# A change to a kernel

A Trainium2 kernel in raw Bass. Each change is traced through the code before it is run; then its result is given, and at the end why.

## The inputs

The reference program's inputs, by name, type and shape:

~~~text
x: float32 [8, 1024, 128]
adj: int32 [8, 1024, 1024]
L0_gnn_W: float32 [128, 128]
L0_gnn_a: float32 [256, 1]
L0_ffn_gamma: float32 [128]
L0_ffn_beta: float32 [128]
L0_ffn_Wr: float32 [128, 8]
L0_ffn_br: float32 [8]
L0_ffn_W1: float32 [8, 128, 256]
L0_ffn_b1: float32 [8, 256]
L0_ffn_W2: float32 [8, 256, 128]
L0_ffn_b2: float32 [8, 128]
L1_gnn_a0: float32 [128]
L1_gnn_a1: float32 [128]
L1_gnn_a2: float32 [128]
L1_gnn_a3: float32 [128]
L1_ffn_Wr: float32 [128, 8]
L1_ffn_br: float32 [8]
L1_ffn_W1: float32 [8, 128, 128]
L1_ffn_b1: float32 [8, 128]
L1_ffn_g1: float32 [8, 128]
L1_ffn_be1: float32 [8, 128]
L1_ffn_m1: float32 [8, 128]
L1_ffn_v1: float32 [8, 128]
L1_ffn_W2: float32 [8, 128, 128]
L1_ffn_b2: float32 [8, 128]
L1_ffn_g2: float32 [8, 128]
L1_ffn_be2: float32 [8, 128]
L1_ffn_m2: float32 [8, 128]
L1_ffn_v2: float32 [8, 128]
L1_ffn_Wo: float32 [8, 128, 128]
L1_ffn_bo: float32 [8, 128]
~~~

## The kernel

This version passes the check below. Parts that the changes do not touch are left out, as marked.

~~~python
from contextlib import ExitStack
from itertools import accumulate
import concourse.bass as bass
from concourse import mybir
F32 = mybir.dt.float32
BF16 = mybir.dt.bfloat16
I32 = mybir.dt.int32
ALU = mybir.AluOpType
ACT = mybir.ActivationFunctionType
AX_X = mybir.AxisListType.X
P = 128
HALF = 512
# ... lines 13 to 27 left out
    def end(self, turns):
        assert self.n == self.per, (self.n, self.per)
        self.base, self.n = self.start + turns * self.per, 0
def wait(eng, sem, value):
    if not isinstance(value, int) or value > 0:
        eng.wait_ge(sem, value)
def reached(n, k):
    return not isinstance(n, int) or n >= k
def program(nc, x, adj, p, out):
    B, N, D = x.shape
    NT = N // P
    E = p["L0_ffn_W1"].shape[0]
    HID = p["L0_ffn_W1"].shape[2]
    HC = HID // P
    assert D == P and N == 2 * HALF and HID == 2 * P and E * HID == 2 * N and E * P == N and N == NT * P
    with ExitStack() as whole:
        sems = []
        def sem(name):
            sems.append(name)
            return whole.enter_context(nc.semaphore(name))
        def sb(name, shape, dt=F32, ctx=whole):
            return ctx.enter_context(nc.sbuf_tensor(name, shape, dt))
        X = sb("X", [P, B * N])
# ... lines 51 to 58 stand in the diff
        order = sb("order", [P, E])
        WIDE = P + 2 + E
        Wg = sb("Wg", [P, WIDE])
        gb = sb("gb", [P, 2])
        W1 = sb("W1", [P, E * HID])
        W2 = sb("W2", [P, E * HC * P])
        Wr0 = sb("Wr0", [P, E])
        br0 = sb("br0", [P, E])
        b20 = sb("b20", [P, E * P])
        V1 = sb("V1", [P, E * P])
        V2 = sb("V2", [P, E * P])
        Vo = sb("Vo", [P, E * P])
        Wr1 = sb("Wr1", [P, E])
        br1 = sb("br1", [P, E])
        bo1 = sb("bo1", [E, P])
        names = ([("L0_ffn_b1", E * HC), ("L0_ffn_gamma", 1), ("L0_ffn_beta", 1)]
                 + [(f"L1_gnn_a{k}", 1) for k in range(4)]
                 + [(f"L1_ffn_{n}", E) for n in ("b1", "g1", "be1", "m1", "v1", "b2", "g2", "be2", "m2", "v2")])
        at, R = {}, 0
        for n, rows in names:
            at[n] = R
            R += rows
        prow = sb("prow", [R, P])
# ... lines 82 to 102 left out
            src = p[n]
            if n == "L0_ffn_b1":
                src = src.rearrange("e (c h) -> (e c) h", h=P)
            elif k == 1:
                src = src.rearrange("(o h) -> o h", o=1)
            loads.append((prow[at[n]:at[n] + k, :], src))
        with ExitStack() as ctx:
            A12 = sb("A12", [P, 2 * P], ctx=ctx)
            products = sb("products", [P, P], ctx=ctx)
            gat_loaded, cstep = sem("gat_loaded"), sem("const_step")
            block = ctx.enter_context(nc.Block())
            @block.sync
            def _(sp):
                sp.dma_start(X[:, 0:N].rearrange("p (t d) -> p t d", t=NT),
                             x[0].rearrange("(t p) d -> p t d", p=P)).then_inc(x_first, 16)
                sp.dma_start(Wg[:, 0:P], p["L0_gnn_W"]).then_inc(gat_loaded, 16)
                sp.dma_start(A12[:, :], p["L0_gnn_a"].rearrange("k o -> o k").to_broadcast([P, 2 * P])
                             ).then_inc(gat_loaded, 16)
                sp.dma_start(Wr0[:, :], p["L0_ffn_Wr"]).then_inc(gat_loaded, 16)
                sp.dma_start(br0[:, :], p["L0_ffn_br"].rearrange("(o e) -> o e", o=1).to_broadcast([P, E])
                             ).then_inc(gat_loaded, 16)
                for k, n in enumerate(("gamma", "beta")):
                    sp.dma_start(gb[:, k:k + 1], p[f"L0_ffn_{n}"].rearrange("(h o) -> h o", o=1)).then_inc(gat_loaded, 16)
# ... lines 126 to 132 stand in the diff
                    c.next()
                pool.wait_ge(cstep, c.now())
                for tile, fill in ((ident, 1.0), (identb, 1.0), (blockI, BLOCKED)):
# ... lines 136 to 142 stand in the diff
                    pool.wait_ge(cstep, c.next())
            @block.vector
            def _(dve):
                dve.wait_ge(gat_loaded, 96)
                nc.vector.tensor_scalar(Wg[:, P + 2:WIDE], Wr0[:, :], gb[:, 0:1], None, ALU.mult).then_inc(gat_loaded, 1)
                for k in range(2):
                    nc.vector.tensor_tensor_reduce(products[:, :], Wg[:, 0:P], A12[:, k * P:(k + 1) * P], 1.0, 0.0, ALU.mult,
                                                   ALU.add, Wg[:, P + k:P + k + 1]).then_inc(gat_loaded, 1)
                    dve.wait_ge(gat_loaded, 98 + k)
        def hold(eng, s, value):
            eng.wait_ge(s, value)
            eng.sem_inc(held, 1)
        def ln_stats(dve, b, ST, MV, stepsem, step, mv_ready):
            for t in range(NT):
                i = nc.vector.bn_stats(ST[:, t, :], X[:, bass.ds(b * N + t * P, P)])
            i.then_inc(stepsem, 1)
            hold(dve, stepsem, step.next())
            for t in range(NT):
                i = nc.vector.bn_aggr(MV[:, t, :], ST[:, t, :])
            i.then_inc(mv_ready, 1)
        def ln_root(pool, b, MV, RS, stepsem, step, mv_ready, rs_ready):
            pool.wait_ge(mv_ready, b + 1)
            nc.gpsimd.tensor_tensor(RS[:, 0, :], MV[:, :, 1], eps8, ALU.add).then_inc(stepsem, 1)
# ... lines 166 to 181 left out
        SEATS = B * N + BLOCK
        SPARE = E * SEATS
        sorted_x = nc.dram_tensor("sorted_x", [E * SEATS + BLOCK, P], F32).ap()
        sorted_y = nc.dram_tensor("sorted_y", [NB * BLOCK, P], F32).ap()
        assert P % E == 0 and P // E * BLOCK >= B * N
        zero = sb("zero", [P, BLOCK])
        sent, tail_rows = [sem(f"b_sent{q}") for q in range(2)], sem("b_tail_rows")
        SENT_LOW, SENT_ALL = (B // 2 - 1) * EACH, B // 2 * EACH
        XTN = sb("XTN", [P, B * N])
        FT = sb("FT", [P, N])
        early = sem("early")
        yb_stored = [sem(f"bb_yb_stored{q}") for q in range(2)]
        a0 = pcol[:, at["L1_gnn_a0"]:at["L1_gnn_a0"] + 1]
        mask0 = XTN[:, 0:2 * N].bitcast(BF16)
        x0t, x0ta = XTN[:, 2 * N:3 * N], XTN[:, 3 * N:4 * N]
        y0, y1 = (XTN[:, n * N:(n + 2) * N].rearrange("p (k d) -> p k d", d=P) for n in (6, 4))
        EARLY, RING = 12, 8
        TAKEN, TO_READY, UNTIL_READY = 5, 10, 11
        with ExitStack() as ctx:
            def tile(name, shape, dt=F32):
                return sb(name, shape, dt, ctx)
            ADJ = XTN[:, :].bitcast(I32).rearrange("p (t n) -> p t n", t=NT)
            HELD = NT * N // 2
# ... lines 205 to 211 stand in the diff
            XN, XNT = FT, tile("XNT", [P, N])
            H = tile("H", [P, 2, NT, WIDE])
# ... lines 214 to 220 stand in the diff
            EL, XR = Vo, [V1, V2]
            XG, STD = tile("XG", [P, 3, NT, E]), tile("STD", [P, NT])
            LG, Q, OH1, OH2, L2, SEAT = (tile(n, [P, NT, E]) for n in ("LG", "Q", "OH1", "OH2", "L2", "SEAT"))
            m1, m2, k1, dd, ex, s1 = (tile(n, [P, NT]) for n in ("m1", "m2", "k1", "dd", "ex", "s1"))
# ... lines 225 to 231 stand in the diff
            pf, ef, used, got, rel = (tile(n, [P, 1]) for n in ("pf", "ef", "used", "got", "rel"))
            ubf, below = tile("ubf", [P, 1], BF16), tile("below", [P, E], BF16)
            taken, rest = tile("taken", [P, 1]), tile("rest", [P, 1])
            within, upto_k = tile("within", [P, 2]), tile("upto_k", [1, 2])
            stored_by, until, UNTIL = tile("stored_by", [1, 2, NB + 1]), tile("until", [1, 2, 2]), tile("UNTIL", [1, 4], I32)
            pick8, full = tile("pick8", [P, E]), tile("full", [P, 1])
            jrow, dest = tile("jrow", [P, 1]), tile("dest", [P, 1])
            tail, koff, kspare = tile("tail", [1, E], I32), tile("koff", [1, NB]), tile("kspare", [1, NB])
            var, half, diff, prod = (tile(n, [P, 2 * E]) for n in ("bn_var", "bn_half", "bn_diff", "bn_prod"))
            lcol, lone = tile("lcol", [P, 1]), tile("lone", [1, 1])
            T = [ctx.enter_context(nc.psum_tensor(f"T{i}", [P, N], F32)) for i in range(2)]
            O = ctx.enter_context(nc.psum_tensor("O", [P, N], F32))
            M = [ctx.enter_context(nc.psum_tensor(f"M{i}", [P, HALF], F32)) for i in range(2)]
            F1T = M[1][:, :].bitcast(BF16)
            mv_ready, xn_ready, dstep, pstep, kept, looked, spread_ready, xr_ready = (sem("a_" + n) for n in (
                "mv_ready", "xn_ready", "dve_step", "pool_step", "kept", "looked", "spread_ready", "xr_ready"))
            xnt_ps, xnt_ready, elt_ps, x_added = ([sem(f"a_{n}{h}") for h in range(2)] for n in (
                "xnt_ps", "xnt_ready", "elt_ps", "x_added"))
            h_ps, h_ready = ([sem(f"a_{n}{k}") for k in range(3)] for n in ("h_ps", "h_ready"))
            root_ready, g_ps, g_ready, f2_ready, f1t_ps, f1r_ready, nm_ready, t_ready, r4_ready, y_ready, pr_ready = (
                sem("a_" + n) for n in ("root_ready", "g_ps", "g_ready", "f2_ready", "f1t_ps", "f1r_ready", "nm_ready", "t_ready", "r4_ready",
                                        "y_ready", "pr_ready"))
            hs_ready, pv_done, ex_ready, el_ready = (sem("a_" + n) for n in ("hs_ready", "pv_done", "ex_ready", "el_ready"))
# ... lines 255 to 273 left out
            bN, bU, bY = ([t[:, h * HALF:(h + 1) * HALF] for h in range(2)] for t in (T[0], T[1], O))
# ... lines 275 to 383 left out
            def _(pool):
                g_ = nc.gpsimd
                steps, consts = Count(), Count()
                def op(f, *a, **k):
                    f(*a, **k).then_inc(cstep, 1)
                    pool.wait_ge(cstep, consts.next())
                def norm(b):
                    pool.wait_ge(mv_ready, b + 1)
                    g_.tensor_tensor(ROOT[:, b % 2, :], SPREAD[:, b % 2, :], half8, ALU.pow).then_inc(pstep, 1)
# ... lines 393 to 395 left out
                    for t in range(NT):
                        i = g_.tensor_scalar(XN[:, t * P:(t + 1) * P], rows(b, t), LESS[:, b % 2, t:t + 1], ROOT[:, b % 2, t:t + 1],
                                            ALU.add, ALU.mult)
                    i.then_inc(xn_ready, 1)
                def root_r(b):
                    pool.wait_ge(spread_ready, b + 1)
                    g_.tensor_tensor(ROOT_R[:, b % 2, :], SPREAD_R[:, b % 2, :], half8, ALU.pow).then_inc(root_ready, 1)
                def norm_r(b):
                    pool.wait_ge(root_ready, b + 1)
                    if b >= 2:
                        pool.wait_ge(sent[b % 2], b // 2 * EACH)
                    for t in range(NT):
                        i = g_.tensor_scalar(XR[b % 2][:, t * P:(t + 1) * P], rows(b, t), LESS_R[:, b % 2, t:t + 1],
                                            ROOT_R[:, b % 2, t:t + 1], ALU.add, ALU.mult)
                    i.then_inc(xr_ready, 1)
                def send(b, kts):
                    for kt in kts:
                        if kt == 0:
                            pool.wait_ge(xr_ready, b + 1)
                            pool.wait_ge(at_ready, b + 1)
                        t = kt % NT
                        g_.indirect_dma_start(sorted_x, bass.IndirectOffsetOnAxis(ap=AT_I[b % 2][:, kt:kt + 1], axis=0),
                                             XR[b % 2][:, t * P:(t + 1) * P], None).then_inc(sent[b % 2], 16)
                g_.memset(XNT[:, 0:P], 1.0 / P).then_inc(g_ready, 1)
                norm(0)
# ... lines 421 to 427 stand in the diff
                op(g_.iota, ik[:, :], [[1, NB]], base=0, channel_multiplier=0)
                g_.tensor_copy(pf[:, :], ip[:, :]).then_inc(masks, 1)
                g_.tensor_copy(kth[:, :], ik[:, :]).then_inc(masks, 1)
                for g in range(G):
                    b, c = g // NT, g % NT
                    sending = b - 2 - (c == 0)
                    if sending == LAST - 2:
                        pool.wait_ge(t_ready, g + 1)
                        if c <= NT // 2:
                            send(sending, range(4 * c - 4, 4 * c))
                    elif sending >= 0:
                        pool.wait_ge(t_ready, g + 1)
                        k = (c - 1) % NT
                        send(sending, (2 * k, 2 * k + 1))
                    if c == 1 and b + 2 < B:
                        norm(b + 2)
                    if c == 5 and b >= 1:
                        root_r(b - 1)
                        norm_r(b - 1)
                    if c == 7 and b == 1:
                        pool.wait_ge(half_ready, 1)
                        pool.wait_ge(var_ready, 2)
                        g_.tensor_tensor(var[:, :], var[:, :], half[:, :], ALU.pow).then_inc(half_ready, 1)
                def send_pair(b, k):
                    send(b, (2 * k, 2 * k + 1))
                def gather(b, t):
                    for k in range(2):
                        col = b * 2 * NT + k * NT + t
                        g_.indirect_dma_start((y0, y1)[b][:, k * NT + t, :], None, sorted_y,
# ... lines 457 to 474 left out
                g_.tensor_tensor(RS0[:, 0, :], MV0[:, :, 1], eps8, ALU.add).then_inc(x0_done, 1)
                pool.wait_ge(x0_done, X0_MEANS + 1)
                g_.tensor_tensor(RS0[:, 1, :], RS0[:, 0, :], half8, ALU.pow).then_inc(x0_done, 1)
# ... lines 478 to 486 left out
            def _(pe):
                def turn_x(b, h):
# ... lines 489 to 494 left out
                    elif b >= 1:
                        pe.wait_ge(f1r_ready, b)
                        if b == 3:
                            pe.wait_ge(pcol_step, 2)
                    for t in range(4 * h, 4 * h + 4):
                        i = pe.transpose(M[h][:, t % 4 * P:(t % 4 + 1) * P], XN[:, t * P:(t + 1) * P], ident[:, :])
# ... lines 501 to 512 left out
                def turn_f1(b):
# ... lines 514 to 516 left out
                    for t in range(NT):
                        i = pe.transpose(F1T[0:3, t * P:(t + 1) * P], F3[:, t, :], identb[:, :])
                    i.then_inc(f1t_ps, 1)
                def turn_el(b, h):
# ... lines 521 to 529 left out
                    for t in range(4 * h, 4 * h + 4):
                        i = pe.transpose(M[h][:, t % 4 * P:(t % 4 + 1) * P], EL[:, t * P:(t + 1) * P], ident[:, :])
# ... lines 532 to 534 left out
                    for t in tiles:
                        i = pe.matmul(M[0][:, t * E:(t + 1) * E], EL[:, t * P:(t + 1) * P], Wg[:, P + 2:WIDE], start=True, stop=True)
                    if tiles[-1] == NT - 1:
                        i.then_inc(lg_ps, 1)
                def rank(b):
                    pe.wait_ge(ch_ready, b + 1)
                    RK = M[0]
                    pe.matmul(RK[:, 0:(NT + 1) * E], before[:, :], CH[:, :, :], start=True, stop=False)
                    for t in range(NT):
                        later = NT - t
                        i = pe.matmul(RK[:, (t + 1) * E:(NT + 1) * E].rearrange("p (l e) -> p l e", e=E), ones[:, :],
                                      CH[:, t:t + 1, :].to_broadcast([P, later, E]), start=False, stop=(t == NT - 1))
                    i.then_inc(rk_ps, 1)
                def logits(g):
                    b, c = g // NT, g % NT
                    if c == 0:
                        pe.wait_ge(f1r_ready, b + 1)
                    if g >= 2:
                        pe.wait_ge(y_ready, g - 1)
                    t = T[g % 2]
                    for h in range(2):
                        for r in range(4 * h, 4 * h + 4):
                            if c == 0:
# ... lines 558 to 564 stand in the diff
                    b, c = g // NT, g % NT
                    pe.wait_ge(hs_ready, g + 1)
                    for h in halves:
# ... lines 568 to 574 stand in the diff
                pe.matmul(M[0][:, 0:E], XNT[:, 0:P], Wg[:, P + 2:WIDE], start=True, stop=True)
                pe.matmul(M[0][:, E:2 * E], XNT[:, P:2 * P], Wr0[:, :], start=True, stop=True).then_inc(g_ps, 1)
                pe.wait_ge(g_ready, 3)
                for h in range(2):
                    turn_x(0, h)
                for k in range(3):
                    project(0, k)
                turn_f1(0)
                for g in range(G):
                    b, c = g // NT, g % NT
                    logits(g)
                    if c == 1 and b < LAST:
                        for h in range(2):
                            turn_x(b + 1, h)
                    if c == 2 and b < LAST:
                        for k in range(2):
                            project(b + 1, k)
                    if c == 3 and b < LAST:
                        project(b + 1, 2)
                    if c == 4 and b >= 1:
                        for h in range(2):
                            turn_el(b - 1, h)
                    if c == 5 and b >= 1:
# ... lines 598 to 600 left out
                    if c == 7 and b == 1:
                        pe.wait_ge(f1r_ready, 3)
                        pe.wait_ge(par_loaded, 16 * len(loads))
                        pe.transpose(M[1][:, 0:R], prow[:, :], ident[0:R, 0:R]).then_inc(pcol_step, 1)
# ... lines 605 to 609 left out
                    if b == LAST and c == 1:
                        pe.wait_ge(table_step, 1)
                        pe.matmul(M[1][:, 0:1], before[:, :], ubf[:, :], start=True, stop=True).then_inc(table_step, 1)
# ... lines 613 to 620 left out
                def turn(k):
# ... lines 622 to 624 left out
                    for t in range(4):
                        j = pe.transpose(bN[k % 2][:, t * P:(t + 1) * P], XB[:, k % 3, t, :], ident[:, :])
# ... lines 627 to 651 left out
                def turn_x0(h):
                    pe.wait_ge(x0_done, X0_NORM)
                    pe.wait_ge(table_step, TO_READY)
                    for t in range(4 * h, 4 * h + 4):
                        j = pe.transpose(XP[h][:, t % 4 * P:(t % 4 + 1) * P], FT[:, t * P:(t + 1) * P], ident[:, :])
                    j.then_inc(x0_done, 1)
                def turn_largest():
                    pe.wait_ge(x_added[1], B)
                    pe.wait_ge(largest_step, 1)
                    pe.transpose(PL[0:1, 0:P], lcol[:, :], ident[:, :]).then_inc(largest_step, 1)
                def rank_blocks():
                    pe.wait_ge(table_step, TAKEN + 1)
                    pe.matmul(TB[:, 0:1], before[:, :], ubf[:, :], start=True, stop=True)
                    pe.matmul(TB[:, 1:1 + E], ones[:, :], below[:, :], start=True, stop=True).then_inc(table_step, 1)
# ... lines 666 to 700 left out
            def _(act):
# ... lines 702 to 736 left out
                def grown(b):
                    if b >= 1:
                        act.wait_ge(lg_ps, b)
                    for h in range(2):
                        act.wait_ge(pv_done, 2 * (b + 1) * NT - 1 + h)
                        nc.scalar.activation(EL[:, h * HALF:(h + 1) * HALF], O[:, h * HALF:(h + 1) * HALF], ACT.Exp,
# ... lines 743 to 835 left out
            def _(dve):
                step = Count()
                v = nc.vector
                def op(f, *a, **k):
                    f(*a, **k).then_inc(dstep, 1)
                    dve.wait_ge(dstep, step.next())
# ... lines 842 to 866 left out
                        dve.wait_ge(x_added[h], b + 1)
                    moments(b)
                    if b >= 2:
                        dve.wait_ge(xr_ready, b - 1)
                    v.tensor_scalar(LESS_R[:, b % 2, :], MV[:, :, 0], -1.0, None, ALU.mult)
                    v.tensor_scalar(SPREAD_R[:, b % 2, :], MV[:, :, 1], 1.0 + EPS, EPS * EPS, ALU.mult, ALU.add
                                    ).then_inc(spread_ready, 1)
                def parts(b):
                    for k in range(3):
                        dve.wait_ge(h_ready[k], b + 1)
                    if b >= 1:
                        dve.wait_ge(f1t_ps, b)
                    q = b % 2
                    op(v.tensor_copy, F3[:, :, 0], H[:, q, :, P])
                    op(v.tensor_tensor, FR[:, :], H[:, q, :, P], F3[:, :, 0], ALU.subtract)
                    op(v.tensor_copy, F3[:, :, 1], FR[:, :])
                    v.tensor_tensor(F3[:, :, 2], FR[:, :], F3[:, :, 1], ALU.subtract)
                    if b >= 2:
                        dve.wait_ge(r4_ready, (b - 1) * NT)
                    v.tensor_scalar(F2[:, q, :], H[:, q, :, P + 1], 4.0, None, ALU.mult).then_inc(f2_ready, 1)
                    op(v.tensor_tensor, STD[:, :], SPREAD[:, q, :], ROOT[:, q, :], ALU.mult)
                    v.tensor_tensor(XG[:, b % 3, :, :], H[:, q, :, P + 2:WIDE], wide(STD[:, :]), ALU.mult)
                def copy_f1(b):
# ... lines 890 to 896 stand in the diff
                        dve.wait_ge(pv_done, 2 * (g - 3))
                    v.tensor_tensor_reduce(Y[:, g % 4, :], T[g % 2][:, :], R4[:, g % 2, :], -SLOPE, 3.0e38, ALU.add,
                                           ALU.min, NMX[:, g % 4:g % 4 + 1]).then_inc(y_ready, 1)
                def share(g):
                    b, c = g // NT, g % NT
                    dve.wait_ge(pr_ready, g + 1)
                    op(v.reciprocal, RZ[:, g % 4:g % 4 + 1], Z[:, g % 4:g % 4 + 1])
                    if g >= 3:
                        dve.wait_ge(pv_done, 2 * (g - 2))
                    v.tensor_scalar(HS[:, g % 3, :], H[:, b % 2, c, 0:P], RZ[:, g % 4:g % 4 + 1], None, ALU.mult
                                    ).then_inc(hs_ready, 1)
                def elu(b):
                    for h in range(2):
                        dve.wait_ge(ex_ready, 2 * b + h + 1)
                        el = EL[:, h * HALF:(h + 1) * HALF]
                        v.scalar_tensor_tensor(out=el, in0=el, scalar=1.0, in1=O[:, h * HALF:(h + 1) * HALF], op0=ALU.min,
                                               op1=ALU.max).then_inc(el_ready, 1)
                def add(b):
                    for h in range(2):
                        dve.wait_ge(elt_ps[h], b + 1)
                        xb = X[:, b * N + h * HALF:b * N + (h + 1) * HALF]
                        v.scalar_tensor_tensor(out=xb, in0=M[h][:, :], scalar=-1.0, in1=xb, op0=ALU.add,
                                               op1=ALU.add).then_inc(x_added[h], 1)
# ... lines 920 to 963 left out
                def block_rows():
                    dve.wait_ge(masks, 2)
                    op(v.tensor_reduce, mine[:, :], ident[:, :].rearrange("p (j e) -> p e j", e=E), AX_X, ALU.add)
# ... lines 967 to 1027 left out
                        op(v.tensor_scalar, stored_by[:, b, 0:NB], kth[0:1, :], upto_k[:, b:b + 1], 16.0, ALU.is_lt, ALU.mult)
                    op(v.tensor_reduce, until[:, :, :], stored_by[:, :, :].rearrange("p b (k q) -> p b q k", q=2), AX_X, ALU.add)
                    v.tensor_copy(UNTIL[:, :], until[:, :, :].rearrange("p b q -> p (b q)")).then_inc(table_step, 1)
                def largest():
                    dve.wait_ge(largest_step, 2)
                    op(v.tensor_reduce, lone[:, :], PL[0:1, 0:P], AX_X, ALU.max)
                    v.tensor_scalar(flag[:, :], lone[:, :], 0.0, None, ALU.is_gt)
                def col(n):
                    return pcol[:, at[f"L1_ffn_{n}"]:at[f"L1_ffn_{n}"] + E]
                def variances():
                    dve.wait_ge(pcol_step, 1)
                    v.tensor_copy(pcol[:, :], M[1][:, 0:R]).then_inc(pcol_step, 1)
                    dve.wait_ge(pcol_step, 2)
                    for k in range(2):
                        v.tensor_scalar(var[:, k * E:(k + 1) * E], col(f"v{k + 1}"), BN_EPS, None, ALU.add).then_inc(var_ready, 1)
                def batch_norms():
                    dve.wait_ge(half_ready, 2)
                    for k in range(2):
                        u, w = diff[:, k * E:(k + 1) * E], prod[:, k * E:(k + 1) * E]
                        s, t = bn[:, 2 * k * E:(2 * k + 1) * E], bn[:, (2 * k + 1) * E:(2 * k + 2) * E]
                        op(v.tensor_tensor, u, col(f"b{k + 1}"), col(f"m{k + 1}"), ALU.subtract)
                        op(v.tensor_tensor, s, col(f"g{k + 1}"), var[:, k * E:(k + 1) * E], ALU.mult)
                        op(v.tensor_tensor, w, u, s, ALU.mult)
# ... lines 1051 to 1057 stand in the diff
                v.memset(stored_by[:, :, :], 0.0)
                dve.wait_ge(x_first, 16)
                stats(0)
                dve.wait_ge(g_ps, 1)
                v.tensor_tensor(Wg[:, P + 2:WIDE], Wg[:, P + 2:WIDE], M[0][:, 0:E], ALU.subtract)
                v.tensor_tensor(br0[:, :], br0[:, :], M[0][:, E:2 * E], ALU.add).then_inc(g_ready, 1)
                for t in range(NT):
                    convert(0, t)
                dve.wait_ge(x_second, 16)
                stats(1)
                parts(0)
                copy_f1(0)
                for g in range(G):
                    b, c = g // NT, g % NT
                    if c == 3 and b >= 1:
                        elu(b - 1)
                    shift(g)
                    if g >= 1:
                        share(g - 1)
                    if c == 0 and b >= 2:
                        seat(b - 2)
                        if b == LAST:
                            full_blocks()
# ... lines 1081 to 1230 left out
        def edge_attention(kinds, ctx, pre):
            def tile(name, shape, dt=F32):
                return sb(pre + name, shape, dt, ctx)
# ... lines 1234 to 1248 left out
            O = ctx.enter_context(nc.psum_tensor(pre + "O", [P, HALF], F32))
            M = ctx.enter_context(nc.psum_tensor(pre + "M", [P, HALF], F32))
# ... lines 1251 to 1317 left out
            def _(pe):
                def turn_x(b, h, second=False):
# ... lines 1320 to 1324 left out
                    for t in range(4):
                        i = pe.transpose(M[:, t * P:(t + 1) * P], XN[:, bass.ts(4 * h + t, P)], ident[:, :])
                    i.then_inc(xt_ps, 1)
                def turn_next(b, h, turned):
# ... lines 1329 to 1333 left out
                    for t in range(4):
                        i = pe.transpose(M[:, t * P:(t + 1) * P], XNN[:, bass.ts(4 * h + t, P)], ident[:, :])
                    i.then_inc(nt_ps, 1)
                def scores(b, r):
                    g = b * NT + r
                    hold(pe, made, g + 1)
                    for k in range(K):
# ... lines 1341 to 1343 left out
                        for h in range(2):
                            pe.matmul(t[:, h * HALF:(h + 1) * HALF], AK[:, r % 2, k, :],
                                      XT[:, bass.ds((b % 2) * N + h * HALF, HALF)], start=True, stop=False)
                            i = pe.matmul(t[:, h * HALF:(h + 1) * HALF], blockI[:, :], NK[:, r % 2, k, h * HALF:(h + 1) * HALF],
                                          start=False, stop=True)
                        i.then_inc(t_ready, 1)
                def turn_p(b, r):
                    pe.wait_ge(pr_ready, b * NT + r + 1)
                    for h in range(2):
                        wait(pe, tp_read[h], b * NT + r)
                        for c in range(4):
                            i = pe.transpose(TP[h][:, c * P:(c + 1) * P], PR[:, r % 2, (4 * h + c) * P:(4 * h + c + 1) * P],
                                             ident[:, :])
                        i.then_inc(tp_ps[h], 1)
                def attend(b, r):
# ... lines 1359 to 1361 left out
                    for h in range(2):
                        hold(pe, tp_read[h], b * NT + r + 1)
                        for c in range(4 * h, 4 * h + 4):
                            i = pe.matmul(O[:, 0:P], PT[:, r % 2, c * P:(c + 1) * P], XB[:, bass.ds((b % 2) * N + c * P, P)],
# ... lines 1366 to 1448 left out
            def _(dve):
# ... lines 1450 to 1486 left out
                def add(b, r):
# ... lines 1488 to 1492 left out
                    nc.vector.scalar_tensor_tensor(out=xb, in0=O[:, 0:P], scalar=RZ[:, r % 2:r % 2 + 1], in1=xb,
# ... lines 1494 to 1551 left out
        def one_kind(ctx):
            def tile(name, shape, dt=F32):
                return sb("f_" + name, shape, dt, ctx)
# ... lines 1555 to 1565 left out
            O = ctx.enter_context(nc.psum_tensor("f_O", [P, HALF], F32))
            M = ctx.enter_context(nc.psum_tensor("f_M", [P, HALF], F32))
# ... lines 1568 to 1656 left out
            def _(pe):
                def turn(use):
# ... lines 1659 to 1662 left out
                    for t in range(4 * h, 4 * h + 4):
                        src = XNN[:, t * P:(t + 1) * P] if kind == "n" else xn(b)[:, t * P:(t + 1) * P]
                        i = pe.transpose(M[:, t % 4 * P:(t % 4 + 1) * P], src, ident[:, :])
                    i.then_inc(m_ps, 1)
                def scores(g):
# ... lines 1668 to 1672 left out
                    for h in range(2):
# ... lines 1674 to 1679 left out
                        i = pe.matmul(T[g % 2][:, h * HALF:(h + 1) * HALF], identb[:, :], mask(g)[:, h * HALF:(h + 1) * HALF],
                                      start=False, stop=True)
                    i.then_inc(t_ready, 1)
                def turn_p(g):
                    pe.wait_ge(pr_ready, g + 1)
                    for h in range(2):
                        if g >= 1:
                            pe.wait_ge(pt_ready[h], g)
                        for c in range(4 * h, 4 * h + 4):
                            i = pe.transpose(TP[h][:, c % 4 * P:(c % 4 + 1) * P], Y[:, g % 3, c * P:(c + 1) * P], ident[:, :])
                        i.then_inc(tp_ps[h], 1)
                def attend(g):
# ... lines 1692 to 1694 left out
                    for h in range(2):
                        pe.wait_ge(pt_ready[h], g + 1)
                        for c in range(4 * h, 4 * h + 4):
                            i = pe.matmul(O[:, 0:P], PT[:, g % 2, c * P:(c + 1) * P], xn(b)[:, c * P:(c + 1) * P],
# ... lines 1699 to 1758 left out
            def _(dve):
# ... lines 1760 to 1770 left out
                def add(g):
# ... lines 1772 to 1776 left out
                    v.scalar_tensor_tensor(out=xb, in0=O[:, 0:P], scalar=RZ[:, g % RING:g % RING + 1], in1=xb, op0=ALU.mult,
# ... lines 1778 to 1852 left out
                    if g >= 2:
                        add(g - 2)
                    if 3 <= g < LAST * NT + 3:
                        stats_next(g - 3)
                    if 4 <= g < LAST * NT + 4:
                        mean_next(g - 4)
                    prepare(g // NT, g % NT)
                    if g >= NT and g % NT == 5:
                        norm_next(g // NT - 1)
                add(G - 2)
                add(G - 1)
        several = nc.values_load(flag[:, :], min_val=0, max_val=1)
        with nc.If(several > 0):
            with ExitStack() as ctx:
                edge_attention(4, ctx, "g_")
        with nc.Else():
            with ExitStack() as ctx:
                one_kind(ctx)
        with ExitStack() as ctx:
            def tile(name, shape, dt=F32):
                return sb(name, shape, dt, ctx)
            S, G, LAST = 2 * E, 2 * E * B, B - 1
            AGO = 20
# ... lines 1876 to 1882 stand in the diff
            XNN = b20
            U1, U2, Y, M = ([ctx.enter_context(nc.psum_tensor(f"e{n}{i}", [P, HALF], F32)) for i in range(2)]
                            for n in ("U1", "U2", "Y", "M"))
            W3T = Y[1][:, :].bitcast(BF16)
            (dstep, mv_ready, rs_ready, xn_ready, m_ps, m_read, lg_ps, lg_ready, ex_ready, w_ready, w3t_ps, wt3_ready, bc_ps,
             bc_read) = (sem("d_" + n) for n in (
                 "dve_step", "mv_ready", "rs_ready", "xn_ready", "m_ps", "m_read", "lg_ps", "lg_ready", "ex_ready", "w_ready",
                 "w3t_ps", "wt3_ready", "bc_ps", "bc_read"))
            u1_ready, h1_ready, u2_ready, h2_ready, gw_ready, y_mm, bias_added = (sem("e_" + n) for n in (
                "u1_ready", "h1_ready", "u2_ready", "h2_ready", "gw_ready", "y_mm", "bias_added"))
            x_added, stored = ([sem(f"e_{n}{h}") for h in range(2)] for n in ("x_added", "stored"))
            def h2(j):
                k = j % AGO
                if k < AGO - 8:
                    return H2[:, k, :]
                k -= AGO - 8
                return (W1, W2)[k // 4][:, k % 4 * HALF:(k % 4 + 1) * HALF]
            def x_half(j):
                b, q = j // S, j // E % 2
                return X[:, b * N + q * HALF:b * N + (q + 1) * HALF]
            block = ctx.enter_context(nc.Block())
            @block.sync
            def _(sp):
# ... lines 1906 to 1919 left out
            def _(pe):
# ... lines 1921 to 1942 left out
                def turn_x(h):
                    pe.wait_ge(xn_ready, h + 1)
                    for t in range(4 * h, 4 * h + 4):
                        i = pe.transpose(M[h][:, t % 4 * P:(t % 4 + 1) * P], XNN[:, t * P:(t + 1) * P], ident[:, :])
# ... lines 1947 to 1957 left out
                def turn_w():
                    pe.wait_ge(w_ready, 1)
                    for t in range(NT):
                        i = pe.transpose(W3T[0:3 * E, t * P:(t + 1) * P], W3[:, t, :], identb[:, :])
                    i.then_inc(w3t_ps, 1)
                    for h in range(2):
                        for t in range(4):
                            i = pe.transpose(M[h][0:E, t * P:(t + 1) * P], W8[:, 4 * h + t, :], ident[:, :])
                        i.then_inc(m_ps, 1)
                def spread(k):
                    if k == 0:
                        pe.wait_ge(wt3_ready, 1)
# ... lines 1970 to 1972 left out
                    pe.matmul(Y[k % 2][:, :], pick[:, e * P:(e + 1) * P], WT3[:, q * HALF:(q + 1) * HALF], start=True, stop=True
                              ).then_inc(bc_ps, 1)
                def bias():
                    for h in range(2):
                        pe.wait_ge(m_read, 3 + h)
                        for t in range(4):
                            i = pe.matmul(M[h][:, t * P:(t + 1) * P], WT8[:, (4 * h + t) * P:(4 * h + t + 1) * P], bo1[:, :],
# ... lines 1980 to 2028 left out
            def _(dve):
                step = Count()
                v = nc.vector
                def op(f, *a, **k):
                    f(*a, **k).then_inc(dstep, 1)
                    dve.wait_ge(dstep, step.next())
# ... lines 2035 to 2046 left out
                        i = v.tensor_scalar(XNN[:, t * P:(t + 1) * P], X[:, LAST * N + t * P:LAST * N + (t + 1) * P],
                                            MV[:, t, 0:1], RS[:, 1, t:t + 1], ALU.subtract, ALU.mult)
                        if t % 4 == 3:
                            i.then_inc(xn_ready, 1)
                    for h in range(2):
                        dve.wait_ge(m_ps, h + 1)
                        v.tensor_copy(XTN[:, LAST * N + h * HALF:LAST * N + (h + 1) * HALF], M[h][:, :]).then_inc(m_read, 1)
                def shares():
                    dve.wait_ge(lg_ps, 1)
                    op(v.scalar_tensor_tensor, out=LG[:, :, :], in0=Y[0][:, 0:NT * E].rearrange("p (t e) -> p t e", e=E),
                       scalar=1.0 / B, in1=br1[:, :].unsqueeze(1).to_broadcast([P, NT, E]), op0=ALU.mult, op1=ALU.add)
                    op(v.tensor_reduce, mx[:, :], LG[:, :, :], AX_X, ALU.max)
                    v.tensor_tensor(LG[:, :, :], LG[:, :, :], wide(mx), ALU.subtract).then_inc(lg_ready, 1)
                    dve.wait_ge(ex_ready, 1)
                    op(v.tensor_reduce, sm[:, :], EX[:, :, :], AX_X, ALU.add)
                    op(v.reciprocal, rs[:, :], sm[:, :])
                    op(v.tensor_tensor, W8[:, :, :], EX[:, :, :], wide(rs), ALU.mult)
                    op(v.tensor_copy, W3[:, :, 0:E], W8[:, :, :])
                    op(v.tensor_tensor, WR[:, :, :], W8[:, :, :], W3[:, :, 0:E], ALU.subtract)
                    op(v.tensor_copy, W3[:, :, E:2 * E], WR[:, :, :])
                    v.tensor_tensor(W3[:, :, 2 * E:3 * E], WR[:, :, :], W3[:, :, E:2 * E], ALU.subtract).then_inc(w_ready, 1)
                def copy_spread(k):
                    dve.wait_ge(bc_ps, k + 1)
                    q, e = k // E, k % E
# ... lines 2071 to 2077 stand in the diff
                    for k in range(6):
                        copy_spread(k)
                    for h in range(2):
                        dve.wait_ge(m_ps, 5 + h)
                        v.tensor_copy(BIAS[:, h * HALF:(h + 1) * HALF], M[h][:, :]).then_inc(m_read, 1)
                    for k in range(6, S):
                        copy_spread(k)
                def weight(j):
                    q, e = j // E % 2, j % E
                    if j == 0:
                        dve.wait_ge(bc_read, S)
                    dve.wait_ge(h2_ready, j + 1)
                    if j >= 2:
                        dve.wait_ge(y_mm, j - 1)
                    v.tensor_tensor(GW[:, j % 2, :], h2(j), WBC[:, e, q * HALF:(q + 1) * HALF], ALU.mult).then_inc(gw_ready, 1)
                def add_bias(j):
                    if j == 0:
                        dve.wait_ge(m_read, 6)
                    v.tensor_tensor(x_half(j), x_half(j), BIAS[:, j // E % 2 * HALF:(j // E % 2 + 1) * HALF], ALU.add
                                    ).then_inc(bias_added, 1)
                def add(j):
# ... lines 2099 to 2104 stand in the diff
                for j in range(G + 4):
                    if j < G:
                        weight(j)
                    if j < G and j % E == 5:
                        add_bias(j - 5)
                    if j >= 11 and j % E == 3:
                        add(j - 11)
_PARAMS = (["L0_gnn_W", "L0_gnn_a"] + [f"L0_ffn_{n}" for n in ("gamma", "beta", "Wr", "br", "W1", "b1", "W2", "b2")]
           + [f"L1_gnn_a{k}" for k in range(4)]
           + [f"L1_ffn_{n}" for n in ("Wr", "br", "W1", "b1", "g1", "be1", "m1", "v1", "W2", "b2", "g2", "be2", "m2", "v2",
                                      "Wo", "bo")])
def kernel(**inputs):
    import numpy as np
    import concourse.bacc as bacc
    from concourse.bass_utils import run_bass_kernel_spmd
    nc = bacc.Bacc("TRN2", target_bir_lowering=False, num_devices=1)
    arrays, given = {}, {}
    for name in ["x", "adj"] + _PARAMS:
        a = np.ascontiguousarray(inputs[name])
        arrays[f"in_{name}"] = a
        given[name] = nc.dram_tensor(f"in_{name}", a.shape, mybir.dt.from_np(a.dtype), kind="ExternalInput").ap()
    x, adj = given.pop("x"), given.pop("adj")
    out = nc.dram_tensor("out_x", x.shape, F32, kind="ExternalOutput").ap()
    program(nc, x, adj, given, out)
    return run_bass_kernel_spmd(nc, [arrays], core_ids=[0]).results[0]["out_x"]
~~~

## The check

Each version is built for the chip and then run in the instruction-level simulator with its race detector on. The run must end, and the outputs must be finite and agree with the reference within bounds. A version can fail by a data race, a semaphore race, a deadlock, NaN or inf, wrong values, a read of memory that it has not written, or a refusal by the build. The simulator fills memory that was never written with NaN and refuses most reads of bytes that still belong to an earlier tile.

## Change 1, to the kernel above

~~~diff
--- before.py
+++ after.py
@@ -51,8 +51,8 @@
         ident = sb("ident", [P, P])
         identb = sb("identb", [P, P], BF16)
         blockI = sb("blockI", [P, P], BF16)
-        ones3 = sb("ones3", [3, P], BF16)
-        pick = sb("pick", [3 * E, E * P], BF16)
+        ones = sb("ones", [P, P], BF16)
+        pick = sb("pick", [P, E * P], BF16)
         minus_half = sb("minus_half", [P, B * NT])
         eps_all = sb("eps_all", [P, B * NT])
         half8, eps8 = minus_half[:, 0:NT], eps_all[:, 0:NT]
@@ -126,7 +126,7 @@
             @block.gpsimd
             def _(pool):
                 c = Count()
-                for tile, value in ((ident, 0.0), (identb, 0.0), (blockI, 0.0), (pick, 0.0), (ones3, 1.0),
+                for tile, value in ((ident, 0.0), (identb, 0.0), (blockI, 0.0), (pick, 0.0), (ones, 1.0),
                                     (minus_half, -0.5), (eps_all, EPS), (minus1, -1.0),
                                     *((order[:, e:e + 1], float(E - e)) for e in range(E))):
                     nc.gpsimd.memset(tile[:, :], value).then_inc(cstep, 1)
@@ -136,7 +136,7 @@
                     nc.gpsimd.affine_select(out=tile[:, :], in_=tile[:, :], compare_op=ALU.not_equal, fill=fill,
                                             base=0, pattern=[[-1, P]], channel_multiplier=1).then_inc(cstep, 1)
                     c.next()
-                v = pick[:, :].rearrange("r (e m) -> r e m", e=E)
+                v = pick[0:3 * E, :].rearrange("r (e m) -> r e m", e=E)
                 for k in range(3):
                     nc.gpsimd.affine_select(out=v, in_=v, compare_op=ALU.not_equal, fill=1.0, base=-k * E,
                                             pattern=[[-1, E], [0, P]], channel_multiplier=1).then_inc(cstep, 1)
@@ -205,7 +205,7 @@
             NMW = tile("NMW", [P, 2 * HELD])
             NM = NMW[:, :].bitcast(BF16).rearrange("p (q t n) -> p q t n", q=2, t=NT)
             seen = tile("seen", [P, 2, N], BF16)
-            one_row = tile("one_row", [1, HALF], BF16)
+            one_row = tile("one_row", [P, HALF], BF16)
             ST, MV = tile("ST", [P, NT, 6]), tile("MV", [P, NT, 2])
             LESS, SPREAD, ROOT, LESS_R, SPREAD_R, ROOT_R = (tile(n, [P, 2, NT]) for n in (
                 "LESS", "SPREAD", "ROOT", "LESS_R", "SPREAD_R", "ROOT_R"))
@@ -214,7 +214,7 @@
             F2 = tile("F2", [P, 2, NT])
             F3 = tile("F3", [P, NT, 3], BF16)
             FR = tile("FR", [P, NT])
-            F1R = tile("F1R", [3, 2, N], BF16)
+            F1R = tile("F1R", [P, 2, N], BF16)
             R4, Y = tile("R4", [P, 2, N]), tile("Y", [P, 4, N])
             NMX, Z, RZ = (tile(n, [P, 4]) for n in ("NMX", "Z", "RZ"))
             HS = tile("HS", [P, 3, P])
@@ -225,7 +225,7 @@
             CH = tile("CH", [P, NT + 1, E], BF16)
             NEXT = tile("NEXT", [P, E])
             AT = tile("AT", [P, 2, NT])
-            before, ones = tile("before", [P, P], BF16), tile("ones", [P, P], BF16)
+            before = tile("before", [P, P], BF16)
             mine, upto = tile("mine", [P, E]), tile("upto", [P, E])
             ip, ik = tile("ip", [P, 1], I32), tile("ik", [P, NB], I32)
             rowno, kth, hot = tile("rowno", [P, 1]), tile("kth", [P, NB]), tile("hot", [P, NB])
@@ -421,7 +421,6 @@
                 norm(1)
                 g_.memset(zero[:, :], 0.0).then_inc(zero_ready, 1)
                 g_.memset(half[:, :], -0.5).then_inc(half_ready, 1)
-                op(g_.memset, ones[:, :], 1.0)
                 g_.affine_select(out=before[:, :], in_=ones[:, :], compare_op=ALU.is_gt, fill=0.0, base=0,
                                 pattern=[[1, P]], channel_multiplier=-1).then_inc(before_ready, 1)
                 op(g_.iota, ip[:, :], [[0, 1]], base=0, channel_multiplier=1)
@@ -558,7 +557,7 @@
                                 pe.wait_ge(nm_ready, b * NT + r + 1)
                             pe.matmul(t[:, r * P:(r + 1) * P], NM[:, b % 2, r, c * P:(c + 1) * P],
                                       identb[:, :], start=(r % 4 == 0), stop=False)
-                        i = pe.matmul(t[:, h * HALF:(h + 1) * HALF], ones3[:, :], F1R[:, b % 2, h * HALF:(h + 1) * HALF],
+                        i = pe.matmul(t[:, h * HALF:(h + 1) * HALF], ones[:, :], F1R[:, b % 2, h * HALF:(h + 1) * HALF],
                                       start=False, stop=True)
                     i.then_inc(t_ready, 1)
                 def attend(g, halves=(0, 1)):
@@ -568,7 +567,7 @@
                         if c == 0:
                             if b >= 1:
                                 pe.wait_ge(el_ready, 2 * b - 1 + h)
-                            pe.matmul(O[:, h * HALF:(h + 1) * HALF], ones3[0:1, :], one_row[:, :], start=True, stop=False)
+                            pe.matmul(O[:, h * HALF:(h + 1) * HALF], ones[:, :], one_row[:, :], start=True, stop=False)
                         pe.matmul(O[:, h * HALF:(h + 1) * HALF], HS[:, g % 3, :], Y[:, g % 4, h * HALF:(h + 1) * HALF],
                                   start=False, stop=(c == NT - 1)).then_inc(pv_done, 1)
                 pe.wait_ge(g_ready, 2)
@@ -890,7 +889,7 @@
                     dve.wait_ge(f1t_ps, b + 1)
                     if b >= 2:
                         dve.wait_ge(t_ready, (b - 1) * NT)
-                    v.tensor_copy(F1R[:, b % 2, :], F1T[0:3, 0:N]).then_inc(f1r_ready, 1)
+                    v.tensor_copy(F1R[0:3, b % 2, :], F1T[0:3, 0:N]).then_inc(f1r_ready, 1)
                 def shift(g):
                     dve.wait_ge(r4_ready, g + 1)
                     if g >= 4:
@@ -1051,7 +1050,9 @@
                         v.tensor_tensor(t, w, col(f"be{k + 1}"), ALU.add)
                 dve.wait_ge(g_ready, 1)
                 v.tensor_scalar(XNT[:, P:2 * P], XNT[:, 0:P], gb[:, 1:2], float(P), ALU.mult, ALU.mult).then_inc(g_ready, 1)
-                v.memset(one_row[:, :], 1.0)
+                v.memset(F1R[:, :, :], 0.0)
+                v.memset(one_row[:, :], 0.0)
+                v.memset(one_row[0:1, :], 1.0)
                 for e in range(E):
                     v.memset(NEXT[:, e:e + 1], float(e * SEATS))
                 v.memset(CH[:, :, :], 0.0)
@@ -1876,7 +1877,7 @@
             BIAS, WBC = tile("BIAS", [P, N]), tile("WBC", [P, E, N])
             LG, EX, W8, WR = (tile("d" + n, [P, NT, E]) for n in ("LG", "EX", "W8", "WR"))
             mx, sm, rs = (tile("d" + n, [P, NT]) for n in ("mx", "sm", "rs"))
-            W3, WT3, WT8 = tile("dW3", [P, NT, 3 * E], BF16), tile("dWT3", [3 * E, N], BF16), tile("dWT8", [E, N])
+            W3, WT3, WT8 = tile("dW3", [P, NT, 3 * E], BF16), tile("dWT3", [P, N], BF16), tile("dWT8", [E, N])
             ST, MV, RS = tile("dST", [P, NT, 6]), tile("dMV", [P, NT, 2]), tile("dRS", [P, 2, NT])
             H1, GW = (tile(n, [P, 2, HALF]) for n in ("H1", "dGW"))
             H2 = tile("H2", [P, AGO - 8, HALF])
@@ -2071,7 +2072,7 @@
                     v.tensor_copy(WBC[:, e, q * HALF:(q + 1) * HALF], Y[k % 2][:, :]).then_inc(bc_read, 1)
                 def copy_shares():
                     dve.wait_ge(w3t_ps, 1)
-                    v.tensor_copy(WT3[:, :], W3T[0:3 * E, 0:N]).then_inc(wt3_ready, 1)
+                    v.tensor_copy(WT3[0:3 * E, :], W3T[0:3 * E, 0:N]).then_inc(wt3_ready, 1)
                     for h in range(2):
                         dve.wait_ge(m_ps, 3 + h)
                         v.tensor_copy(WT8[:, h * HALF:(h + 1) * HALF], M[h][0:E, :]).then_inc(m_read, 1)
@@ -2099,6 +2100,7 @@
                     dve.wait_ge(bias_added, j // E + 1)
                     dve.wait_ge(y_mm, j + E)
                     v.tensor_tensor(x_half(j), Y[j // E % 2][:, :], x_half(j), ALU.add).then_inc(x_added[j // E % 2], 1)
+                v.memset(WT3[:, :], 0.0)
                 last_norm()
                 shares()
                 copy_shares()
~~~

### Trace

1. The diff, in order.
   - `ones3` [3,P] becomes `ones` [P,P], BF16, in the outer scope. `pick` grows from 3*E = 24 rows to 128.
   - The constants loop fills `ones` instead of `ones3`.
   - The affine_select view becomes `pick[0:3 * E, :]`.
   - `one_row` grows from 1 to 128 rows, and `F1R` from 3 to 128.
   - The local `ones` is dropped, and `op(g_.memset, ones...)` with it.
   - `logits` and `attend` take `ones[:, :]` as the stationary operand, contracting over 128 rows.
   - `copy_f1` writes `F1R[0:3, ...]`.
   - Vector memsets are added for `F1R` (0), `one_row` (0) and `one_row[0:1]` (1).
   - `WT3` grows from 24 to 128 rows, its copy goes to `[0:3 * E]`, and a memset of it opens the last block's vector code.
   - No semaphore and no PSUM tile is added.

2. Space. The free size per partition is unchanged: `ones` P*2 = 256 bytes, as `ones3` had; `pick` E*P*2 = 2048; `one_row` 1024; `F1R` 2*1024*2 = 4096; `WT3` 2048. A tensor with few partitions already reserves its bytes on all 128, so extra rows cost nothing. The attention scope loses one 256-byte tile. No space failure follows.

3. Constants block. Does the `cstep` count move? The list has the same number of entries, each with one increment and one `c.next()`, then `pool.wait_ge(cstep, c.now())`. `pick` is now zeroed on 128 rows. The three affine_selects run on partitions 0..23 with `base=-k * E`, pattern [-1,E],[0,P] and multiplier 1: row r gets 1.0 where r - kE - e = 0. For k=0 these are rows 0..7, for k=1 rows 8..15, for k=2 rows 16..23. Each is followed by `pool.wait_ge(cstep, c.next())`. Rows 24..127 stay 0, as written by the memset.

4. Removed `op(g_.memset, ones[:, :], 1.0)`. It took one increment of `cstep` and one local wait. The next printed users are `op(g_.iota, ip...)` and `op(g_.iota, ik...)`. Formerly they were numbered 2 and 3 if nothing earlier used `op`; now 1 and 2. Both the increment and `consts.next()` go away together, so no wait asks for a missing count. The later `pf` copy reads `ip` after that iota's wait. Whether another engine waits on this `cstep` stands in lines left out; the printed cross-engine signals for these masks are `before_ready` and `masks`, which keep their counts.

5. Does affine_select still read a finished `ones`? It is filled by Pool in the earlier block, and Pool waited there on `cstep` for all the memsets before its selects and its last `c.next()`. The attention block comes later. So `before` gets the same input. `rank` and `rank_blocks` read `ones` as [P,P] BF16 ones, the same shape and values as the dropped local tile. The name is not rebound by any printed line.

6. `logits`. Stationary `ones[:, :]` is [128,128], moving `F1R[:, b % 2, h * HALF:...]` is [128,512], both BF16 from partition 0. Output is one 2 KiB bank, `start=False`, over the same columns as the mask matmuls. Sum = rows 0..2 of `F1R` plus 125 rows times 1.0. Are the 125 rows finite zeros? `v.memset(F1R[:, :, :], 0.0)` covers both slots. `copy_f1(0)` then writes rows 0..2 of slot 0, `copy_f1(1)` slot 1, `copy_f1(2)` slot 0 again; rows 3..127 are never touched by a printed line. Values for b=0, a middle b and LAST equal the three-row sum.

7. Ordering for `F1R`. The memset and `copy_f1(0)` are both on the vector engine; between them stand `wait_ge(x_first,16)`, `wait_ge(g_ps,1)`, and the `op` waits on `dstep` within `parts(0)`. Each `op` wait follows completion of an instruction later than the memset on a strict FIFO engine. TensorE first reads after `pe.wait_ge(f1r_ready, b + 1)`, incremented by the copy, behind the memset. For b>=2 the slot reuse is held by `t_ready >= (b - 1) * NT`: at b=2 it waits for 8, all of batch 0's logits. That guards the same slot as before.

8. `attend`. At c=0 the matmul is `ones` [128,128] by `one_row` [128,512] with `start=True`. Row 0 gives 1.0, rows 1..127 give 0, so O starts at 1.0 as before. TensorE reads it after `hs_ready >= g + 1`, whose first increment by `share(0)` is far behind the memsets in the same queue. Its partner `ones` is complete from the first block.

9. The two adjacent memsets: `v.memset(one_row[:, :], 0.0)` and `v.memset(one_row[0:1, :], 1.0)` overlap on partition 0, with no wait between. Can the zero land after the one? The Trainium skill page on VectorE says a next op does not start until the pipeline empties, but warns that this drain does not make a same-engine read-after-write safe; its measured cases are reads. Here there is no read, only two writes by one FIFO engine through its own write path. The final 1.0 is expected. Whether the race detector demands a semaphore for such a pair is not settled by the skill. In the first block, `products` is overwritten only after `wait_ge(gat_loaded, 98)`, which shows caution but not a need. This remains the residual doubt.

10. Are the memsets legal? Each is BF16 in SBUF starting at partition 0, with even counts: 2048, 512, 512 and 1024 elements. They have no SBUF tensor input, so the two-input quadrant hazard does not arise.

11. Last block. `v.memset(WT3[:, :], 0.0)` runs first on the vector engine. `copy_shares` writes rows 0..23 after `last_norm()` and `shares()`, which contain many `op` waits, and after its own wait on `w3t_ps`, so the overlap of writes is ordered. `spread` reads all 128 rows with `pick[:, e * P:(e + 1) * P]` after `wt3_ready >= 1` at k=0. Later k follow on the same queue. Rows 24..127 are 0*0, finite; for e=0 the sum takes rows 0, 8, 16 and for e=7 rows 7, 15, 23, as before. The preceding scopes' memory is reused across a block end, just as the other tiles of this scope are.

12. Wait cycles. The new memsets wait on nothing and come after `g_ready`'s second increment, so the TensorE start `pe.wait_ge(g_ready, 2)` is not delayed behind them. `g_ps` comes back, then `g_ready` 3. No cycle appears.

13. Leftover uses of `ones3`: every printed one is renamed; left-out lines are unchanged and cannot be judged.

14. Weighing. Padding is by exact zeros written before first read, the sums are unchanged, and semaphore counts shrink in pairs. The riskiest new access is the unguarded write pair on `one_row`; the FIFO order of one vector queue closes the value question, with a data race report the one plausible failure. The forecast is a pass.

Verdict before the run: it passes the check (chance of passing: 84 in 100).

### Result

The version failed with a data race.

~~~text
RaceCondition: Single-core race (core 0)
WRITE(one_row) without proper synchronization with prior op WRITE(one_row) which is DVE instruction #8, but this WRITE is only synchronized with DVE instructions through #5.
Prior Instruction I-6574 : DVE Memset out=[dt.uint32@one_row_set:[[256, 128], [1, 256]]] mode=Const constant=0 
Current Instruction I-6575 : DVE Memset out=[dt.bfloat16@one_row_set:[[512, 1], [1, 512]]] mode=Const constant=16256 
~~~

## Trying a fix

Step 9 found this: the prior write, DVE instruction #8, is `v.memset(one_row[:, :], 0.0)`, and the current one is `v.memset(one_row[0:1, :], 1.0)`, synchronized only through #5. The pair needs a completion wait between its halves, which the vector engine's `op` supplies.

~~~diff
--- before.py
+++ after.py
@@ -1052,5 +1052,5 @@
                 v.tensor_scalar(XNT[:, P:2 * P], XNT[:, 0:P], gb[:, 1:2], float(P), ALU.mult, ALU.mult).then_inc(g_ready, 1)
                 v.memset(F1R[:, :, :], 0.0)
-                v.memset(one_row[:, :], 0.0)
+                op(v.memset, one_row[:, :], 0.0)
                 v.memset(one_row[0:1, :], 1.0)
                 for e in range(E):
~~~

The zero fill now increments `dstep`, and the vector engine waits for that count before writing 1.0 to row 0. The increment and `step.next()` move together, so later local waits stay matched; a left-out fixed count on `dstep` would break that, but is unlikely. The `F1R` and `WT3` memsets are followed by `op` waits before their rows are overwritten. No space is added. A later fault hidden by this early stop is the main risk. Chance of passing: 88 in 100.

The patched version passed the check.

The run confirms that one completion wait between the two `one_row` writes is enough for the check; the version was not run on a chip. The patch cures the fault and keeps the 128-row padding. The wait also holds every later vector instruction of the queue until the zero fill has completed. The plain `F1R` and `WT3` memsets passed as they stand. The forecast's view of `dstep` counts in left-out lines was a guess.

## Why change 1 failed

The rule that decides the case comes from the check's message: on VectorE, a write that overlaps an earlier write of the same engine must be synchronized with the completion of that write, and queue order does not count. Before the change `one_row` was written once, by `v.memset(one_row[:, :], 1.0)`, so there was no pair to order.

Whether a chip would be harmed is unclear. The Trainium skill's VectorE page says that the DRAIN is no data-visibility fence, but its measured cases are read-after-write. The chip was not run.

The trace in hindsight. Step 9 found the exact pair and closed it wrongly: "there is no read, only two writes by one FIFO engine through its own write path". It took issue order as enough and left the checker's demand as a "residual doubt", which step 14 outweighed with "the FIFO order of one vector queue".

The printed code pointed the other way. Both `tensor_tensor_reduce` instructions write `products`, and `dve.wait_ge(gat_loaded, 98 + k)` asks for 98 after the first, which is 96 + 1 + 1. Step 9 cited this wait and took it for caution. The vector engine's `op` helper likewise waits after each instruction that it issues.

For `F1R` and `WT3`, steps 7 and 11 rely on `op` waits for later instructions of the same queue, and the patched version passed with both memsets left plain. The difference is that a wait for a later completion stands between the memset and the overlapping copy there, while no wait at all stood between the two `one_row` writes.

To carry over. When two writes on VectorE overlap, as a zero fill and a partial refill of one tensor do, look between them for a wait that covers the completion of the first write, or of a later compute instruction of the same queue, or for an explicit drain. In raw Bass under this race detector, queue order on VectorE does not order them.
